# A change to a kernel

A Trainium2 kernel in raw Bass. Each change is traced through the code before it is run; then its result is given, and at the end why.

## The inputs

From the reference program:

~~~python
kernel_name = 'mk_gnn_resnorm_d2_gnn_r32_5ad580'
~~~

The reference program's inputs, by name, type and shape:

~~~text
x: float32 [3125, 64]
src: int32 [100000]
dst: int32 [100000]
edge_attr_16: float32 [100000, 16]
edge_type_4: int32 [100000]
L0_gnn_W1e: float32 [144, 64]
L0_gnn_b1e: float32 [64]
L0_gnn_W2e: float32 [64, 64]
L0_gnn_b2e: float32 [64]
L0_gnn_W1n: float32 [128, 64]
L0_gnn_b1n: float32 [64]
L0_gnn_W2n: float32 [64, 64]
L0_gnn_b2n: float32 [64]
L1_gnn_W0: float32 [4, 64, 64]
L1_gnn_root0: float32 [64, 64]
L1_gnn_b0: float32 [64]
L1_gnn_W1: float32 [4, 64, 64]
L1_gnn_root1: float32 [64, 64]
L1_gnn_b1: float32 [64]
L1_gnn_W2: float32 [4, 64, 64]
L1_gnn_root2: float32 [64, 64]
L1_gnn_b2: float32 [64]
~~~

## The kernel

This version passes the check below. Parts that the changes do not touch are left out, as marked.

~~~python
from contextlib import ExitStack
import concourse.bass as bass
from concourse import mybir
ALU = mybir.AluOpType
ACT = mybir.ActivationFunctionType
X_AXIS = mybir.AxisListType.X
F32 = mybir.dt.float32
BF16 = mybir.dt.bfloat16
I32 = mybir.dt.int32
U32 = mybir.dt.uint32
I16 = mybir.dt.int16
U16 = mybir.dt.uint16
P = 128
HID = 64
EPS = 1e-5
GT = 8
REC = HID + 4
ROW0, ROW1, PLACE, TYPE = HID, HID + 1, HID + 2, HID + 3
PER_BANK = 512 // REC
def gnn_kernel(nc, x, src, dst, edge_attr, edge_type, W1e, b1e, W2e, b2e, W1n, b1n, W2n, b2n,
               rel_w, rel_root, rel_b, out):
    N = x.shape[0]
    E, ED = edge_attr.shape
    R = rel_w[0].shape[0]
    NB = -(-N // P)
    NP = NB * P
    LAST = N - (NB - 1) * P
    EP = 125
    EC = E // EP
    EG = EC // GT
    TILES = (E + NB * (P - 1)) // P
    NG = -(-TILES // GT)
    QUADS = NG // 4
    GP = GT - 1
    LAST_TILES = TILES - (NG - 1) * GT
    BANKS = -(-NB // PER_BANK)
    CH = -(-NB // 4)
    LAYERS = 3
    assert EP * EC == E and EG % 2 == 0 and NG % 4 == 1 and GT * ED == P and R == 4
    recs = nc.dram_tensor("recs", [NG * GT * P, REC], F32, kind="Internal").ap()
    table0 = nc.dram_tensor("table0", [NP, HID], F32, kind="Internal").ap()
    table1 = nc.dram_tensor("table1", [NP * R, HID], F32, kind="Internal").ap()
    src_rows = nc.dram_tensor("src_rows", [NG, P], I16, kind="Internal").ap()
    recs_by_group = recs.rearrange("(g p j) w -> p g (j w)", p=P, j=GT)
    last_tile_src = recs.rearrange("(g p j) w -> g p j w", p=P, j=GT)[:, :, GT - 1, ROW0:ROW0 + 1]
    def chunk(c):
        return range(4 * c, min(4 * c + 4, NB))
    with ExitStack() as ctx:
        def sb(name, shape, dt=F32):
            return ctx.enter_context(nc.sbuf_tensor(name, shape, dt))
        def ps(name, shape, dt=F32):
            return ctx.enter_context(nc.psum_tensor(name, shape, dt))
        def sem(name):
            return ctx.enter_context(nc.semaphore(name))
# ... lines 55 to 57 left out
        before = sb("before", [P, P])
# ... lines 59 to 63 left out
        node_grid = sb("node_grid", [P, NB, P], I16)
# ... lines 65 to 74 left out
        w2n = sb("w2n", [HID, HID])
        b1n_c = sb("b1n_c", [HID, 1])
        b2n_c = sb("b2n_c", [HID, 1])
        w_rel = [sb(f"w_rel{l}", [HID, R + 1, HID]) for l in range(LAYERS)]
        b_rel = [sb(f"b_rel{l}", [P, HID]) for l in range(LAYERS)]
        xn = sb("xn", [P, NB, HID])
        x1 = sb("x1", [P, NB, HID])
# ... lines 82 to 88 left out
        arena2 = sb("arena2", [P, 8 * EC + 1664])
# ... lines 90 to 93 left out
        weight = arena2[:, 0:NG * GT * R].rearrange("p (t r) -> p t r", r=R)
        def edge_row(k, dt=F32):
            return arena2[0:EP, k * EC:(k + 1) * EC].bitcast(dt)
        src_i, dst_i, type_i, part_i = (edge_row(k, I32) for k in range(4))
        block_f, rank, slot_f = (edge_row(k) for k in range(4, 7))
        slot_i = edge_row(7, I32)
        mean_t = arena2[0:HID + 1, 0:NP]
        hidden = arena2[0:HID, NP:2 * NP]
        mean_n = arena2[:, 2 * NP:2 * NP + NB * (HID + 1)].rearrange("p (b w) -> p b w", b=NB)
        arena3 = sb("arena3", [P, 4 * EC])
        meta = arena3[0:EP, :].rearrange("p (e w) -> p e w", w=4)
        meta_i = meta.bitcast(I32)
        src_onehot = [arena3[:, s * NB * P // 2:(s + 1) * NB * P // 2].bitcast(BF16)
                      .rearrange("p (b e) -> p b e", b=NB) for s in range(2)]
        arena4 = sb("arena4", [P, NB * 3 * HID // 2])
        addr = arena4[0:EP, 0:EC].bitcast(I32)
        src_split = arena4[:].bitcast(BF16).rearrange("p (b k f) -> p b k f", b=NB, k=3)
# ... lines 111 to 117 left out
        off_i = sb("off_i", [P, GT], I32)
        offsets = sb("offsets", [1, NG * GT], I32)
        ea = [sb(f"ea{s}", [EP, P]) for s in range(2)]
        ea_t = [sb(f"ea_t{s}", [P, EP]) for s in range(2)]
        addr_out = [sb(f"addr_out{s}", [EP, GT], I32) for s in range(2)]
        rec_in = [sb(f"rec_in{s}", [P, GT, REC]) for s in range(4)]
        src_in = [sb(f"src_in{s}", [P, P], I16) for s in range(4)]
        src_cols = sb("src_cols", [NG, P], I32)
        src_cols16 = sb("src_cols16", [NG, P], I16)
        rows = [sb(f"rows{s}", [P, GP, HID]) for s in range(2)]
        src_row = [sb(f"src_row{s}", [P, 2 * HID]) for s in range(2)]
        src_t = [sb(f"src_t{s}", [HID, P]) for s in range(2)]
        by_type = [sb(f"by_type{s}", [P, R, HID]) for s in range(2)]
        onehot_b = [sb(f"onehot_b{s}", [P, GT, P], BF16) for s in range(2)]
        onehot = [sb(f"onehot{s}", [P, GT, P]) for s in range(2)]
        onehot_t = [sb(f"onehot_t{s}", [P, GT, P]) for s in range(2)]
        z = [sb(f"z{s}", [P, GT, HID]) for s in range(2)]
        msg = [sb(f"msg{s}", [P, GT, REC]) for s in range(2)]
        rec_out = [msg[s][0:EP, :, :] for s in range(2)]
        no_edge = rec_in[3]
        is_type = [sb(f"is_type{s}", [P, GT, R]) for s in range(2)]
        share = [sb(f"share{s}", [P, GT]) for s in range(2)]
        sums = ps("sums", [P, BANKS * 512])
        sums_v = sums[:].rearrange("p (a b) -> p a b", a=BANKS)
        work = [ps(f"work{k}", [P, 512]) for k in range(4)]
        turned = work[0][:].bitcast(BF16)
        src_ps = work[1]
        gathered_ps = [work[2 + s] for s in range(2)]
        def bank_blocks(c):
            return range(PER_BANK * c, min(PER_BANK * c + PER_BANK, NB))
        def bank_view(t, c, a, b):
            n = len(bank_blocks(c))
            return t[:, c, 0:n * REC].rearrange("p (i w) -> p i w", w=REC)[:, :, a:b]
# ... lines 151 to 153 left out
        weights_in = sem("weights_in")
        zeroed = sem("zeroed")
        rel_in = sem("rel_in")
        x_in = sem("x_in")
        edges_in = sem("edges_in")
        recs_blank = sem("recs_blank")
        dve_step = sem("dve_step")
# ... lines 161 to 180 left out
        rel_mm = sem("rel_mm")
# ... lines 182 to 200 left out
        src_cols_in = sem("src_cols_in")
        src_rows_stored = sem("src_rows_stored")
        src_onehot_made = sem("src_onehot_made")
        src_gathered = sem("src_gathered")
        src_out = sem("src_out")
        src_cols_cast = sem("src_cols_cast")
        src_turned = sem("src_turned")
        src_t_out = sem("src_t_out")
# ... lines 209 to 213 left out
        onehot_t_out = sem("onehot_t_out")
        terms_gathered = sem("terms_gathered")
# ... lines 216 to 219 left out
        def done(n, start=2):
            return n + 1 + start
        def reusable(n):
            return n + 1
        RECS = 4
        USES = [QUADS + 1, QUADS, QUADS, QUADS]
        ROWS_LAYER = [16 * (GP * 2 * QUADS + LAST_TILES), 16 * GP * 2 * QUADS]
        def rows_landed(l, i, u, nt):
            return ROWS_LAYER[u % 2] * l + 16 * GP * (2 * i + u // 2) + 16 * nt
        def groups(eng, body):
            with eng.Fori(0, QUADS) as i:
                for u in range(4):
                    body(i, u, GP)
            body(QUADS, 0, LAST_TILES)
        def staged_groups(eng, ahead, body, body_first=False, before=None):
            ahead(0, 0)
            with eng.Fori(0, QUADS) as i:
# ... lines 237 to 249 left out
        def _(sp):
            for t, a in ((dst_i, dst), (src_i, src), (type_i, edge_type)):
                sp.dma_start(t, a.rearrange("(p e) -> p e", p=EP)).then_inc(edges_in, 16)
            sp.wait_ge(zeroed, 1)
            sp.dma_start(xn[:, 0:NB - 1, :],
                         x[0:(NB - 1) * P, :].rearrange("(b p) f -> p b f", p=P)).then_inc(x_in, 16)
            sp.dma_start(xn[0:LAST, NB - 1, :], x[(NB - 1) * P:N, :]).then_inc(x_in, 16)
            attr = edge_attr.rearrange("(p e) f -> p (e f)", p=EP)
            def load_attr(g, s):
                sp.wait_ge(ea_turned, g + 1)
                sp.dma_start(ea[s][:], attr[:, bass.ds(g * P, P)]).then_inc(ea_in[s], 16)
            def store_table0(l):
                sp.wait_ge(src_terms_out, CH * (l + 1))
                sp.dma_start(table0.rearrange("(b p) f -> p b f", p=P), hn[:]).then_inc(table_stored, 16)
            store_table0(0)
            sp.wait_ge(off_ready, 1)
            sp.dma_start(offsets[0:1, :], off_i[0:NG, :]).then_inc(offsets_in, 16)
            with sp.Fori(0, EG // 2) as i:
                for s in range(2):
                    load_attr(2 * i + s, s)
            for s in range(2):
                sp.wait_ge(rec_stored[s], 16 * GT * (EG // 2))
            sp.dma_start(src_cols[:].bitcast(F32).unsqueeze(2), last_tile_src,
                         allow_slow_non_contiguous=True).then_inc(src_cols_in, 16)
            sp.wait_ge(src_cols_cast, 1)
            sp.dma_start(src_rows, src_cols16[:]).then_inc(src_rows_stored, 16)
            sp.wait_ge(src_rows_stored, 16)
            for l in range(2 * LAYERS):
                if 0 < l < LAYERS:
                    store_table0(l)
                if l >= LAYERS:
                    k = l - LAYERS
                    sp.wait_ge(y_out, NB * (k + 1))
                    sp.dma_start(table1.rearrange("(b p r) f -> p b (r f)", p=P, r=R),
                                 y_rows).then_inc(table_stored, 16)
                def load_group(i, u, nt, l=l):
                    g = 4 * i + u
                    sp.wait_ge(rec_used, done(l * NG + g - 4, RECS))
                    sp.dma_start(rec_in[u][:].rearrange("p j w -> p (j w)"),
                                 recs_by_group[:, bass.ds(g, 1), :].rearrange("p a w -> p (a w)")
                                 ).then_inc(rec_loaded[u], 16)
                    sp.dma_start(src_in[u][:], src_rows[bass.ds(g, 1), :].to_broadcast([P, P])
                                 ).then_inc(rec_loaded[u], 16)
                groups(sp, load_group)
            sp.wait_ge(normed, 2)
            sp.dma_start(out[0:(NB - 1) * P, :].rearrange("(b p) f -> p b f", p=P),
                         hn[:, 0:NB - 1, :]).then_inc(stored, 16)
            sp.dma_start(out[(NB - 1) * P:N, :], hn[0:LAST, NB - 1, :]).then_inc(stored, 16)
            sp.wait_ge(stored, 32)
        @block.gpsimd
        def _(pool):
# ... lines 301 to 319 left out
            for l in range(2 * LAYERS):
# ... lines 321 to 323 left out
                def gather(i, u, nt, l=l):
                    n = l * NG + 4 * i + u
                    s = u % 2
                    pool.wait_ge(rec_used, done(n - 2, RECS))
                    pool.wait_ge(rec_loaded[u], 32 * (l * USES[u] + i + 1))
                    pool.sem_inc(gather_go, 1)
                    for j in range(nt):
                        pool.indirect_dma_start(
                            rows[s][:, j, :], None, table,
                            bass.IndirectOffsetOnAxis(ap=rec_in[u][:, j, field:field + 1].bitcast(U32), axis=0)
                        ).then_inc(rows_in[s], 16)
                groups(pool, gather)
        @block.scalar
        def _(act):
# ... lines 338 to 348 left out
            act.dma_start(b2n_c[:], b2n.rearrange("(f a) -> f a", a=1)).then_inc(weights_in, 16)
            act.dma_start(recs_by_group, no_edge[:].rearrange("p j w -> p (j w)").unsqueeze(1)
                          .to_broadcast([P, NG, GT * REC])).then_inc(recs_blank, 16)
            for l in range(LAYERS):
                act.dma_start(w_rel[l][:, 0:R, :], rel_w[l].rearrange("r i o -> i r o")).then_inc(rel_in, 16)
                act.dma_start(w_rel[l][:, R, :], rel_root[l]).then_inc(rel_in, 16)
                act.dma_start(b_rel[l][:], rel_b[l].partition_broadcast(P)).then_inc(rel_in, 16)
            def turn_state(t):
                for c in range(CH):
                    w = P * len(chunk(c))
                    act.wait_ge(turn_mm, CH * t + c + 1)
                    act.copy(cat[0:HID, 512 * c:512 * c + w], work[c % 2][0:HID, 0:w]).then_inc(turn_out, 1)
            def source_terms(l):
                for c in range(CH):
                    n = len(chunk(c))
                    act.wait_ge(term_mm, CH * l + c + 1)
                    act.copy(hn[:, 4 * c:4 * c + n, :],
                             work[c % 4][:, 0:P * n].rearrange("p (b w) -> p b w", b=n)[:, :, 0:HID]
                             ).then_inc(src_terms_out, 1)
# ... lines 368 to 371 left out
            with act.Fori(0, EG // 2) as i:
                for s in range(2):
                    g = 2 * i + s
                    act.wait_ge(ea_turned, done(g))
                    act.wait_ge(term_e_mm, reusable(g))
                    act.copy(ea_t[s][:], work[s][:, 0:EP]).then_inc(ea_t_out, 1)
            for l in range(2 * LAYERS):
                if 0 < l < LAYERS:
                    source_terms(l)
                if l >= LAYERS:
# ... lines 382 to 387 left out
                    for b in range(NB):
                        act.wait_ge(rel_mm, NB * k + b + 1)
                        act.copy(y_rows[:, b, :], work[b % 4][:, 0:R * HID]).then_inc(y_out, 1)
                def one_hots(i, u, l=l):
                    n = l * NG + 4 * i + u
                    s = u % 2
                    if l <= LAYERS:
                        act.wait_ge(onehot_turned, done(n))
                        act.wait_ge(terms_gathered, reusable(n))
                        act.copy(onehot_t[s][:].rearrange("p j n -> p (j n)"), turned).then_inc(onehot_t_out, 1)
                    act.wait_ge(onehot_made, done(n))
                    act.wait_ge(summed, reusable(n))
                    act.copy(onehot[s][:], onehot_b[s][:]).then_inc(onehot_out, 1)
                def messages(i, u, nt, l=l):
                    n = l * NG + 4 * i + u
                    s = u % 2
                    if l >= LAYERS:
                        m = n - LAYERS * NG
                        act.wait_ge(src_turned, m + 1)
                        act.wait_ge(terms_gathered, reusable(n))
                        act.copy(src_t[s][:], gathered_ps[s][0:HID, HID:HID + P]).then_inc(src_t_out, 1)
                    if l < LAYERS:
                        act.wait_ge(z_ready, done(n))
                        act.activation(msg[s][:, :, 0:HID], z[s][:], ACT.Silu).then_inc(msg_ready, 1)
                staged_groups(act, one_hots, messages, body_first=l >= LAYERS)
                if l < LAYERS:
                    for c in range(CH):
                        w = P * len(chunk(c))
                        act.wait_ge(mean_turned, CH * l + c + 1)
                        act.copy(mean_t[:, 512 * c:512 * c + w], work[c % 2][0:HID + 1, 0:w]).then_inc(mean_t_out, 1)
                    for c in range(CH):
                        w = P * len(chunk(c))
                        act.wait_ge(agg_mm, CH * l + c + 1)
                        act.copy(cat[HID:P, 512 * c:512 * c + w], work[2 + c % 2][HID:P, 0:w]).then_inc(agg_out, 1)
                    for c in range(CH):
                        w = P * len(chunk(c))
# ... lines 424 to 430 left out
        def _(pe):
# ... lines 432 to 434 left out
            def turn_state(t, nodes):
                for c in range(CH):
                    if c >= 2:
                        pe.wait_ge(turn_out, CH * t + c - 1)
                    for m, b in enumerate(chunk(c)):
                        ins = pe.transpose(work[c % 2][0:HID, m * P:(m + 1) * P], nodes[:, b, :], ident[:])
                    ins.then_inc(turn_mm, 1)
            def terms(l):
                for c in range(CH):
                    if c >= 4:
                        pe.wait_ge(src_terms_out, CH * l + c - 3)
                        pe.wait_ge(dst_terms_out, CH * l + c - 3)
                    for m, b in enumerate(chunk(c)):
                        ins = pe.matmul(work[c % 4][:, m * P:(m + 1) * P], cat[0:HID, b * P:(b + 1) * P],
                                        w_ab[:], start=True, stop=True)
                    ins.then_inc(term_mm, 1)
# ... lines 451 to 453 left out
            pe.matmul(work[0][0:EP, 0:NB], before[0:EP, 0:EP], count[:], start=True, stop=True)
            pe.matmul(work[1][:, 0:NB], ones[0:EP, :], count[:], start=True, stop=True).then_inc(count_mm, 1)
            pe.wait_ge(dve_step, RANKED)
            pe.wait_ge(weights_in, 16 * (GT + 9))
# ... lines 458 to 462 left out
            with pe.Fori(0, EG // 2) as i:
                for s in range(2):
                    g = 2 * i + s
                    pe.wait_ge(ea_in[s], 16 * (i + 1))
                    pe.wait_ge(ea_t_out, reusable(g))
                    pe.transpose(work[s][:, 0:EP], ea[s][:], ident[0:EP, 0:EP]).then_inc(ea_turned, 1)
                    pe.wait_ge(ea_t_out, done(g))
                    pe.wait_ge(rec_made, 3 * g + 1)
                    pe.matmul(work[2 + s][0:EP, :], ea_t[s][:], we8[:].rearrange("p i f -> p (i f)"),
                              start=True, stop=True).then_inc(term_e_mm, 1)
            pe.wait_ge(offsets_in, 16)
            pe.wait_ge(consts_cast, 1)
            pe.wait_ge(rec_made, 3 * EG + 6)
            for l in range(2 * LAYERS):
# ... lines 477 to 482 left out
                if l >= LAYERS:
                    k = l - LAYERS
                    if k == 0:
                        pe.wait_ge(rel_in, 16 * 3 * LAYERS)
                        pe.wait_ge(state_ready, CH * LAYERS)
                        for c in range(-(-NB // 8)):
                            if c >= 2:
                                pe.wait_ge(back_out, c - 1)
                            for m, b in enumerate(range(8 * c, min(8 * c + 8, NB))):
                                ins = pe.transpose(work[c % 2][:, m * HID:(m + 1) * HID],
                                                   cat[0:HID, b * P:(b + 1) * P], ident[0:HID, 0:HID])
                            ins.then_inc(back_mm, 1)
                        pe.wait_ge(normed, 1)
                    else:
                        pe.wait_ge(layer_out, k)
                    turn_state(1 + k, x1 if k == 0 else hn)
                    pe.wait_ge(turn_out, CH * (2 + k))
                    for b in range(NB):
                        if b >= 4:
                            pe.wait_ge(y_out, NB * k + b - 3)
                            pe.wait_ge(root_out, NB * k + b - 3)
                        pe.matmul(work[b % 4][:, 0:(R + 1) * HID], cat[0:HID, b * P:(b + 1) * P],
                                  w_rel[k][:].rearrange("i r o -> i (r o)"), start=True, stop=True).then_inc(rel_mm, 1)
                    pe.wait_ge(y_out, NB * (k + 1))
                    pe.wait_ge(root_out, NB * (k + 1))
                pe.wait_ge(split_ready, l + 1)
                for a in range(BANKS):
                    pe.matmul(sums_v[:, a, :], zeros_b[:, 0:P], zeros_b[:], start=True, stop=True)
                def turn_one_hots(g, u, l=l):
                    n = l * NG + g
                    s = u % 2
                    if l > LAYERS:
                        return
                    pe.wait_ge(onehot_made, done(n))
                    pe.wait_ge(onehot_t_out, done(n - 1))
                    for j in range(GT):
                        ins = pe.transpose(turned[:, j * P:(j + 1) * P], onehot_b[s][:, j, :], ident_b[:])
                    ins.then_inc(onehot_turned, 1)
                def gather_sources(g, u, l=l):
                    n = l * NG + g
                    s = u % 2
                    pe.wait_ge(src_onehot_made, done(n))
                    pe.wait_ge(src_out, done(n - 1))
                    for b in range(NB):
                        ins = pe.matmul(src_ps[:, 0:3 * HID], src_onehot[s][:, b, :],
                                        src_split[:, b, :, :].rearrange("p k f -> p (k f)"),
                                        start=(b == 0), stop=(b == NB - 1))
                    ins.then_inc(src_gathered, 1)
                def tile_offsets(g):
                    loads[0] += 1
                    regs = [pe.alloc_register(f"off{loads[0]}_{j}") for j in range(GT)]
                    pe.load(regs, offsets[0:1, bass.ds(GT * g, GT)])
                    return regs, [pe.snap(r, min_val=0, max_val=512 * (BANKS - 1) + REC * (PER_BANK - 1))
                                  for r in regs]
                def gather_terms(g, u, l=l):
# ... lines 538 to 542 left out
                    if l <= LAYERS:
                        pe.wait_ge(onehot_t_out, done(n))
                        a, w = (0, HID) if l < LAYERS else (HID, R)
                        for j in range(GT):
# ... lines 547 to 550 left out
                    if l < LAYERS:
                        ins.then_inc(terms_gathered, 1)
                    else:
                        pe.wait_ge(src_out, done(n))
                        pe.transpose(gathered_ps[s][:, HID:HID + P], src_row[s][:], ident[:]).then_inc(src_turned, 1)
                def relate(g, u, l=l):
                    n = l * NG + g
                    s = u % 2
                    pe.wait_ge(src_t_out, n - LAYERS * NG + 1)
                    pe.matmul(gathered_ps[s][:, R * HID:2 * R * HID], src_t[s][:],
                              w_rel[l - LAYERS][:, 0:R, :].rearrange("i r o -> i (r o)"),
                              start=True, stop=True).then_inc(terms_gathered, 1)
                def add_up(g, u, l=l):
                    n = l * NG + g
                    s = u % 2
                    regs, off = tile_offsets(g)
                    pe.wait_ge(onehot_out, done(n))
                    pe.wait_ge(msg_ready, done(n))
                    w = REC if l < LAYERS else HID
                    for j in range(GT):
                        ins = pe.matmul(sums[:, bass.ds(off[j], w)], onehot[s][:, j, :], msg[s][:, j, 0:w],
                                        start=False, stop=True, skip_group_check=True)
                    ins.then_inc(summed, 1)
                    for r in regs:
                        pe.free_register(r)
# ... lines 576 to 599 left out
                if l < LAYERS:
# ... lines 601 to 607 left out
                    for c in range(CH):
# ... lines 609 to 612 left out
                        pe.matmul(work[2 + c % 2][:, 0:w], w2e[:], mean_t[:, 512 * c:512 * c + w],
                                  start=True, stop=True).then_inc(agg_mm, 1)
                    for c in range(CH):
                        w = P * len(chunk(c))
# ... lines 617 to 619 left out
                        pe.matmul(work[c % 2][0:HID, 0:w], w1n[:], cat[:, 512 * c:512 * c + w],
                                  start=True, stop=True).then_inc(hidden_mm, 1)
                    for c in range(CH):
                        w = P * len(chunk(c))
# ... lines 624 to 626 left out
                        pe.matmul(work[2 + c % 2][0:HID, 0:w], w2n[:], hidden[:, 512 * c:512 * c + w],
                                  start=True, stop=True).then_inc(delta_mm, 1)
        @block.vector
        def _(dve):
            steps = [0]
            def step(ins):
                steps[0] += 1
                ins.then_inc(dve_step, 1)
                dve.wait_ge(dve_step, steps[0])
# ... lines 636 to 651 left out
            def destination_terms(l):
                for c in range(CH):
                    dve.wait_ge(src_terms_out, CH * l + c + 1)
                    for m, b in enumerate(chunk(c)):
                        at = REC * (b % PER_BANK)
                        ins = dve.tensor_copy(dst_terms[:, b // PER_BANK, at:at + HID],
                                              work[c % 4][:, m * P + HID:(m + 1) * P])
                    ins.then_inc(dst_terms_out, 1)
# ... lines 660 to 699 left out
            def make_records(g, i, s, first):
                dve.wait_ge(term_e_mm, done(g))
                if not first:
                    dve.wait_ge(rec_stored[s], 16 * GT * i)
                dve.tensor_tensor(rec_out[s][:, :, 0:HID],
                                  work[2 + s][0:EP, :].rearrange("p (j f) -> p j f", j=GT),
                                  b1e_all[0:EP, :].unsqueeze(1).to_broadcast([EP, GT, HID]),
                                  ALU.add).then_inc(rec_made, 1)
                dve.tensor_copy(rec_out[s][:, :, HID:REC].bitcast(I32),
                                meta_i[:, bass.ds(GT * g, GT), :]).then_inc(rec_made, 1)
                dve.tensor_copy(addr_out[s][:], addr[:, bass.ds(GT * g, GT)]).then_inc(rec_made, 1)
            dve.sem_inc(rec_made, 6)
            for s in range(2):
# ... lines 713 to 716 left out
            dve.wait_ge(rec_made, 3 * EG + 6)
            for q in (onehot_made, src_onehot_made, src_out, z_ready, msg_ready):
                dve.sem_inc(q, 2)
            dve.sem_inc(rec_used, RECS)
            dve.wait_ge(src_cols_in, 16)
            dve.tensor_copy(src_cols16[:], src_cols[:]).then_inc(src_cols_cast, 1)
            def split(nodes):
                step(dve.tensor_copy(src_split[:, :, 0, :], nodes))
                step(dve.tensor_tensor(v, nodes, src_split[:, :, 0, :], ALU.subtract))
                step(dve.tensor_copy(src_split[:, :, 1, :], v))
                step(dve.tensor_tensor(v, v, src_split[:, :, 1, :], ALU.subtract))
                dve.tensor_copy(src_split[:, :, 2, :], v).then_inc(split_ready, 1)
            def norm(t, res):
                step(dve.tensor_reduce(stat[:, 0, :], v, X_AXIS, ALU.add))
                step(dve.tensor_scalar(stat[:, 0, :], stat[:, 0, :], 1.0 / HID, None, ALU.mult))
                step(dve.tensor_tensor(v, v, stat[:, 0, :].unsqueeze(2).to_broadcast([P, NB, HID]), ALU.subtract))
                step(dve.tensor_tensor(res[:], v, v, ALU.mult))
                dve.tensor_reduce(stat[:, 1, :], res[:], X_AXIS, ALU.add).then_inc(var_ready, 1)
                dve.wait_ge(sd_ready, t)
                step(dve.reciprocal(stat[:, 3, :], stat[:, 2, :]))
                dve.tensor_tensor(res[:], v, stat[:, 3, :].unsqueeze(2).to_broadcast([P, NB, HID]),
                                  ALU.mult).then_inc(normed, 1)
            for l in range(2 * LAYERS):
                if 0 < l < LAYERS:
                    destination_terms(l)
                if l >= LAYERS:
                    k = l - LAYERS
                    if k == 0:
                        for c in range(-(-NB // 8)):
                            n = min(8, NB - 8 * c)
                            dve.wait_ge(back_mm, c + 1)
                            dve.tensor_tensor(v[:, 8 * c:8 * c + n, :],
                                              work[c % 2][:, 0:n * HID].rearrange("p (b f) -> p b f", b=n),
                                              xn[:, 8 * c:8 * c + n, :], ALU.add).then_inc(back_out, 1)
                        dve.wait_ge(back_out, -(-NB // 8))
                        norm(1, x1)
                        dve.wait_ge(rel_in, 16 * 3 * LAYERS)
                    for b in range(NB):
                        dve.wait_ge(y_out, NB * k + b + 1)
                        dve.tensor_tensor(root[:, b, :], work[b % 4][:, R * HID:(R + 1) * HID], b_rel[k][:],
                                          ALU.add).then_inc(root_out, 1)
                dve.wait_ge(src_terms_out, CH * min(l + 1, LAYERS))
                split(hn[:] if l != LAYERS else x1[:])
                def one_hots(i, u, l=l):
# ... lines 761 to 767 left out
                    for j in range(GT):
                        ins = dve.tensor_scalar(onehot_b[s][:, j, :], iota_b[:], rec[:, j, PLACE:PLACE + 1], None,
                                                ALU.is_equal)
                    ins.then_inc(onehot_made, 1)
                    dve.wait_ge(src_gathered, reusable(n))
                    dve.tensor_tensor(src_onehot[s], src_in[u][:].unsqueeze(1).to_broadcast([P, NB, P]),
                                      node_grid[:],
                                      ALU.is_equal).then_inc(src_onehot_made, 1)
                def source_sum(i, u, l=l):
                    n = l * NG + 4 * i + u
                    s = u % 2
                    dve.wait_ge(src_gathered, done(n))
                    if l >= LAYERS:
                        dve.wait_ge(terms_gathered, reusable(n))
                    dve.tensor_reduce(src_row[s][:, 0:HID], src_ps[:, 0:3 * HID].rearrange("p (k f) -> p f k", k=3),
                                      X_AXIS, ALU.add).then_inc(src_out, 1)
                def messages(i, u, nt, l=l):
                    n = l * NG + 4 * i + u
                    s = u % 2
                    rec = rec_in[u]
                    types = rec[:, :, TYPE:TYPE + 1].to_broadcast([P, GT, R])
                    type_row = iota_r[:].unsqueeze(1).to_broadcast([P, GT, R])
                    dve.wait_ge(summed, reusable(n))
                    if l < LAYERS:
                        dve.tensor_tensor(msg[s][:, :, HID:REC], type_row, types, ALU.is_equal)
                        source_sum(i, u)
                        dve.wait_ge(rows_in[s], rows_landed(l, i, u, nt))
                        dve.wait_ge(msg_ready, reusable(n))
                        dve.tensor_tensor(z[s][:, 0:GP, :], rows[s][:], rec[:, 0:GP, 0:HID], ALU.add)
                        dve.wait_ge(src_out, done(n))
                        dve.tensor_tensor(z[s][:, GP, :], src_row[s][:, 0:HID], rec[:, GP, 0:HID],
                                          ALU.add).then_inc(rec_used, 1)
                        dve.wait_ge(terms_gathered, done(n))
                        dve.wait_ge(rec_used, done(n, RECS))
                        dve.tensor_tensor(z[s][:], z[s][:], gathered_ps[s][:].rearrange("p (j f) -> p j f", j=GT),
                                          ALU.add).then_inc(z_ready, 1)
                    else:
                        k = l - LAYERS
                        m = 4 * (n - LAYERS * NG)
                        slots = weight[:, bass.ds(GT * (n - l * NG), GT), :]
                        last = weight[:, bass.ds(GT * (n - l * NG) + GP, 1), :].rearrange("p a r -> p (a r)")
                        if k == 0:
                            dve.tensor_tensor(is_type[s][:], type_row, types, ALU.is_equal).then_inc(share_step, 1)
                            dve.wait_ge(share_step, m + 1)
                            dve.wait_ge(terms_gathered, done(n))
                            dve.tensor_tensor(slots, is_type[s][:],
                                              gathered_ps[s][:, 0:GT * R].rearrange("p (j r) -> p j r", j=GT),
                                              ALU.mult).then_inc(share_step, 1)
                        else:
                            dve.wait_ge(terms_gathered, done(n))
                            dve.sem_inc(share_step, 2)
                        dve.wait_ge(share_step, m + 2)
                        dve.tensor_tensor(by_type[s][:],
                                          gathered_ps[s][:, R * HID:2 * R * HID].rearrange("p (r f) -> p r f", r=R),
                                          last.unsqueeze(2).to_broadcast([P, R, HID]),
                                          ALU.mult).then_inc(z_ready, 1)
                        dve.tensor_reduce(share[s][:], slots, X_AXIS, ALU.add).then_inc(share_step, 1)
                        dve.wait_ge(z_ready, done(n))
                        dve.tensor_reduce(msg[s][:, GP, 0:HID], by_type[s][:].rearrange("p r f -> p f r"),
                                          X_AXIS, ALU.add).then_inc(share_step, 1)
                        dve.wait_ge(share_step, m + 3)
                        dve.wait_ge(rows_in[s], rows_landed(l, i, u, nt))
                        dve.tensor_tensor(msg[s][:, 0:GP, 0:HID], rows[s][:],
                                          share[s][:, 0:GP].unsqueeze(2).to_broadcast([P, GP, HID]),
                                          ALU.mult).then_inc(msg_ready, 1)
                        dve.wait_ge(msg_ready, done(n))
                        dve.sem_inc(rec_used, 1)
                staged_groups(dve, one_hots, messages, before=source_sum if l >= LAYERS else None)
                dve.wait_ge(summed, done(l * NG + NG - 1))
                if l < LAYERS:
# ... lines 838 to 876 left out
RANKED = 11
_L0 = ['L0_gnn_' + n for n in ('W1e', 'b1e', 'W2e', 'b2e', 'W1n', 'b1n', 'W2n', 'b2n')]
_INS = ['x', 'src', 'dst', 'edge_attr_16', 'edge_type_4'] + _L0 + [
    f'L1_gnn_{n}{l}' for n in ('W', 'root', 'b') for l in range(3)]
def kernel(**inputs):
# ... lines 882 to 887 left out
    for name in _INS:
        a = _np.ascontiguousarray(inputs[name])
        arrays[f"in_{name}_dram"] = a
        args.append(nc.dram_tensor(f"in_{name}_dram", a.shape, _mybir.dt.from_np(a.dtype), kind="ExternalInput").ap())
    out = nc.dram_tensor("out_0_dram", args[0].shape, _mybir.dt.float32, kind="ExternalOutput").ap()
# ... lines 893 to 896 left out
~~~

## The check

Each version is built for the chip and then run in the instruction-level simulator with its race detector on. The run must end, and the outputs must be finite and agree with the reference within bounds. A version can fail by a data race, a semaphore race, a deadlock, NaN or inf, wrong values, a read of memory that it has not written, or a refusal by the build. The simulator fills memory that was never written with NaN and refuses most reads of bytes that still belong to an earlier tile. The race detector takes semaphore waits and drains, with what follows from them, as order. Queue order serves between TensorE's matmuls and transposes, except in the row-tile case below; on another engine it does not order a compute instruction's write after an earlier compute instruction's read, whatever the distance. It also counts as data races, when nothing orders them, two engines on one PSUM bank and 32-partition quadrant, reads included; two matmuls from different row tiles of one tiling mode into one bank and quadrant; and two Pool instructions in which different Q7 cores both read or both write the same 16 partitions, the cores being counted from each operand's start partition. A wait on an engine's compute instruction covers its earlier compute instructions. Most reads of SBUF or PSUM bytes last written under another tensor's name are refused, padding included.

## Change 1, to the kernel above

~~~diff
--- before.py
+++ after.py
@@ -40,9 +40,9 @@
     recs = nc.dram_tensor("recs", [NG * GT * P, REC], F32, kind="Internal").ap()
     table0 = nc.dram_tensor("table0", [NP, HID], F32, kind="Internal").ap()
     table1 = nc.dram_tensor("table1", [NP * R, HID], F32, kind="Internal").ap()
-    src_rows = nc.dram_tensor("src_rows", [NG, P], I16, kind="Internal").ap()
+    src_rows = nc.dram_tensor("src_rows", [NG, 2, P], I16, kind="Internal").ap()
     recs_by_group = recs.rearrange("(g p j) w -> p g (j w)", p=P, j=GT)
-    last_tile_src = recs.rearrange("(g p j) w -> g p j w", p=P, j=GT)[:, :, GT - 1, ROW0:ROW0 + 1]
+    tile_src = recs.rearrange("(g p j) w -> g p j w", p=P, j=GT)[:, :, :, ROW0:ROW0 + 1]
     def chunk(c):
         return range(4 * c, min(4 * c + 4, NB))
     with ExitStack() as ctx:
@@ -75,7 +75,7 @@
         w2n = sb("w2n", [HID, HID])
         b1n_c = sb("b1n_c", [HID, 1])
         b2n_c = sb("b2n_c", [HID, 1])
-        w_rel = [sb(f"w_rel{l}", [HID, R + 1, HID]) for l in range(LAYERS)]
+        w_rel = [sb(f"w_rel{l}", [P, R + 1, HID]) for l in range(LAYERS)]
         b_rel = [sb(f"b_rel{l}", [P, HID]) for l in range(LAYERS)]
         xn = sb("xn", [P, NB, HID])
         x1 = sb("x1", [P, NB, HID])
@@ -121,16 +121,19 @@
         ea_t = [sb(f"ea_t{s}", [P, EP]) for s in range(2)]
         addr_out = [sb(f"addr_out{s}", [EP, GT], I32) for s in range(2)]
         rec_in = [sb(f"rec_in{s}", [P, GT, REC]) for s in range(4)]
-        src_in = [sb(f"src_in{s}", [P, P], I16) for s in range(4)]
-        src_cols = sb("src_cols", [NG, P], I32)
-        src_cols16 = sb("src_cols16", [NG, P], I16)
+        src_in = [sb(f"src_in{s}", [P, 1 + s % 2, P], I16) for s in range(4)]
+        src_cols = ea[0][0:NG, :].bitcast(I32)
+        src_cols16 = ea[1][0:NG, 0:P // 2].bitcast(I16)
         rows = [sb(f"rows{s}", [P, GP, HID]) for s in range(2)]
         src_row = [sb(f"src_row{s}", [P, 2 * HID]) for s in range(2)]
-        src_t = [sb(f"src_t{s}", [HID, P]) for s in range(2)]
-        by_type = [sb(f"by_type{s}", [P, R, HID]) for s in range(2)]
+        src_t = [sb(f"src_t{s}", [P, P]) for s in range(2)]
+        by_type = [sb(f"by_type{s}", [P, 1 + s, R, HID]) for s in range(2)]
         onehot_b = [sb(f"onehot_b{s}", [P, GT, P], BF16) for s in range(2)]
         onehot = [sb(f"onehot{s}", [P, GT, P]) for s in range(2)]
-        onehot_t = [sb(f"onehot_t{s}", [P, GT, P]) for s in range(2)]
+        onehot_ts = sb("onehot_ts", [P, 2, GT, P])
+        onehot_t = [onehot_ts[:, s, :, :] for s in range(2)]
+        src_onehot_2 = (onehot_ts[:].rearrange("p s j n -> p (s j n)")[:, 0:NB * P // 2].bitcast(BF16)
+                        .rearrange("p (b e) -> p b e", b=NB))
         z = [sb(f"z{s}", [P, GT, HID]) for s in range(2)]
         msg = [sb(f"msg{s}", [P, GT, REC]) for s in range(2)]
         rec_out = [msg[s][0:EP, :, :] for s in range(2)]
@@ -223,9 +226,13 @@
             return n + 1
         RECS = 4
         USES = [QUADS + 1, QUADS, QUADS, QUADS]
-        ROWS_LAYER = [16 * (GP * 2 * QUADS + LAST_TILES), 16 * GP * 2 * QUADS]
+        def by_dma(l, u):
+            return GP - 1 if l > LAYERS and u % 2 else GP
+        def rows_of_layer(l, s):
+            return 16 * (by_dma(l, s) * 2 * QUADS + (LAST_TILES if s == 0 else 0))
         def rows_landed(l, i, u, nt):
-            return ROWS_LAYER[u % 2] * l + 16 * GP * (2 * i + u // 2) + 16 * nt
+            before = sum(rows_of_layer(k, u % 2) for k in range(l))
+            return before + 16 * by_dma(l, u) * (2 * i + u // 2) + 16 * min(nt, by_dma(l, u))
         def groups(eng, body):
             with eng.Fori(0, QUADS) as i:
                 for u in range(4):
@@ -269,14 +276,20 @@
                     load_attr(2 * i + s, s)
             for s in range(2):
                 sp.wait_ge(rec_stored[s], 16 * GT * (EG // 2))
-            sp.dma_start(src_cols[:].bitcast(F32).unsqueeze(2), last_tile_src,
-                         allow_slow_non_contiguous=True).then_inc(src_cols_in, 16)
-            sp.wait_ge(src_cols_cast, 1)
-            sp.dma_start(src_rows, src_cols16[:]).then_inc(src_rows_stored, 16)
-            sp.wait_ge(src_rows_stored, 16)
+            def load_src_cols(m):
+                sp.dma_start(ea[0][0:NG, :].unsqueeze(2), tile_src[:, :, GT - 1 - m, :],
+                             allow_slow_non_contiguous=True).then_inc(src_cols_in, 16)
+            def store_src_rows(m):
+                sp.wait_ge(src_cols_cast, m + 1)
+                sp.dma_start(src_rows[:, m, :], src_cols16).then_inc(src_rows_stored, 16)
+                sp.wait_ge(src_rows_stored, 16 * (m + 1))
+            load_src_cols(0)
+            store_src_rows(0)
             for l in range(2 * LAYERS):
                 if 0 < l < LAYERS:
                     store_table0(l)
+                if l == 2:
+                    store_src_rows(1)
                 if l >= LAYERS:
                     k = l - LAYERS
                     sp.wait_ge(y_out, NB * (k + 1))
@@ -288,9 +301,12 @@
                     sp.dma_start(rec_in[u][:].rearrange("p j w -> p (j w)"),
                                  recs_by_group[:, bass.ds(g, 1), :].rearrange("p a w -> p (a w)")
                                  ).then_inc(rec_loaded[u], 16)
-                    sp.dma_start(src_in[u][:], src_rows[bass.ds(g, 1), :].to_broadcast([P, P])
+                    m = GT - by_dma(l, u)
+                    sp.dma_start(src_in[u][:, 0:m, :], src_rows[bass.ds(g, 1), 0:m, :].to_broadcast([P, m, P])
                                  ).then_inc(rec_loaded[u], 16)
                 groups(sp, load_group)
+                if l == 0:
+                    load_src_cols(1)
             sp.wait_ge(normed, 2)
             sp.dma_start(out[0:(NB - 1) * P, :].rearrange("(b p) f -> p b f", p=P),
                          hn[:, 0:NB - 1, :]).then_inc(stored, 16)
@@ -327,7 +343,7 @@
                     pool.wait_ge(rec_used, done(n - 2, RECS))
                     pool.wait_ge(rec_loaded[u], 32 * (l * USES[u] + i + 1))
                     pool.sem_inc(gather_go, 1)
-                    for j in range(nt):
+                    for j in range(min(nt, by_dma(l, u))):
                         pool.indirect_dma_start(
                             rows[s][:, j, :], None, table,
                             bass.IndirectOffsetOnAxis(ap=rec_in[u][:, j, field:field + 1].bitcast(U32), axis=0)
@@ -350,8 +366,10 @@
             act.dma_start(recs_by_group, no_edge[:].rearrange("p j w -> p (j w)").unsqueeze(1)
                           .to_broadcast([P, NG, GT * REC])).then_inc(recs_blank, 16)
             for l in range(LAYERS):
-                act.dma_start(w_rel[l][:, 0:R, :], rel_w[l].rearrange("r i o -> i r o")).then_inc(rel_in, 16)
-                act.dma_start(w_rel[l][:, R, :], rel_root[l]).then_inc(rel_in, 16)
+                for h in range(2):
+                    act.dma_start(w_rel[l][h * HID:(h + 1) * HID, 0:R, :],
+                                  rel_w[l].rearrange("r i o -> i r o")).then_inc(rel_in, 16)
+                act.dma_start(w_rel[l][0:HID, R, :], rel_root[l]).then_inc(rel_in, 16)
                 act.dma_start(b_rel[l][:], rel_b[l].partition_broadcast(P)).then_inc(rel_in, 16)
             def turn_state(t):
                 for c in range(CH):
@@ -394,7 +412,7 @@
                     if l <= LAYERS:
                         act.wait_ge(onehot_turned, done(n))
                         act.wait_ge(terms_gathered, reusable(n))
-                        act.copy(onehot_t[s][:].rearrange("p j n -> p (j n)"), turned).then_inc(onehot_t_out, 1)
+                        act.copy(onehot_t[s].rearrange("p j n -> p (j n)"), turned).then_inc(onehot_t_out, 1)
                     act.wait_ge(onehot_made, done(n))
                     act.wait_ge(summed, reusable(n))
                     act.copy(onehot[s][:], onehot_b[s][:]).then_inc(onehot_out, 1)
@@ -405,7 +423,8 @@
                         m = n - LAYERS * NG
                         act.wait_ge(src_turned, m + 1)
                         act.wait_ge(terms_gathered, reusable(n))
-                        act.copy(src_t[s][:], gathered_ps[s][0:HID, HID:HID + P]).then_inc(src_t_out, 1)
+                        h = HID * (GT - by_dma(l, u))
+                        act.copy(src_t[s][0:h, :], gathered_ps[s][0:h, HID:HID + P]).then_inc(src_t_out, 1)
                     if l < LAYERS:
                         act.wait_ge(z_ready, done(n))
                         act.activation(msg[s][:, :, 0:HID], z[s][:], ACT.Silu).then_inc(msg_ready, 1)
@@ -483,7 +502,7 @@
                 if l >= LAYERS:
                     k = l - LAYERS
                     if k == 0:
-                        pe.wait_ge(rel_in, 16 * 3 * LAYERS)
+                        pe.wait_ge(rel_in, 16 * 4 * LAYERS)
                         pe.wait_ge(state_ready, CH * LAYERS)
                         for c in range(-(-NB // 8)):
                             if c >= 2:
@@ -502,7 +521,7 @@
                             pe.wait_ge(y_out, NB * k + b - 3)
                             pe.wait_ge(root_out, NB * k + b - 3)
                         pe.matmul(work[b % 4][:, 0:(R + 1) * HID], cat[0:HID, b * P:(b + 1) * P],
-                                  w_rel[k][:].rearrange("i r o -> i (r o)"), start=True, stop=True).then_inc(rel_mm, 1)
+                                  w_rel[k][0:HID, :, :].rearrange("i r o -> i (r o)"), start=True, stop=True).then_inc(rel_mm, 1)
                     pe.wait_ge(y_out, NB * (k + 1))
                     pe.wait_ge(root_out, NB * (k + 1))
                 pe.wait_ge(split_ready, l + 1)
@@ -523,10 +542,12 @@
                     s = u % 2
                     pe.wait_ge(src_onehot_made, done(n))
                     pe.wait_ge(src_out, done(n - 1))
-                    for b in range(NB):
-                        ins = pe.matmul(src_ps[:, 0:3 * HID], src_onehot[s][:, b, :],
-                                        src_split[:, b, :, :].rearrange("p k f -> p (k f)"),
-                                        start=(b == 0), stop=(b == NB - 1))
+                    for m in range(GT - by_dma(l, u)):
+                        source_nodes = src_onehot_2 if m else src_onehot[s]
+                        for b in range(NB):
+                            ins = pe.matmul(src_ps[:, m * 3 * HID:(m + 1) * 3 * HID], source_nodes[:, b, :],
+                                            src_split[:, b, :, :].rearrange("p k f -> p (k f)"),
+                                            start=(b == 0), stop=(b == NB - 1))
                     ins.then_inc(src_gathered, 1)
                 def tile_offsets(g):
                     loads[0] += 1
@@ -557,9 +578,12 @@
                     n = l * NG + g
                     s = u % 2
                     pe.wait_ge(src_t_out, n - LAYERS * NG + 1)
-                    pe.matmul(gathered_ps[s][:, R * HID:2 * R * HID], src_t[s][:],
-                              w_rel[l - LAYERS][:, 0:R, :].rearrange("i r o -> i (r o)"),
-                              start=True, stop=True).then_inc(terms_gathered, 1)
+                    for m in range(GT - by_dma(l, u)):
+                        half = slice(m * HID, (m + 1) * HID)
+                        ins = pe.matmul(gathered_ps[s][:, (1 - m) * R * HID:(2 - m) * R * HID], src_t[s][half, :],
+                                        w_rel[l - LAYERS][half, 0:R, :].rearrange("i r o -> i (r o)"),
+                                        start=True, stop=True)
+                    ins.then_inc(terms_gathered, 1)
                 def add_up(g, u, l=l):
                     n = l * NG + g
                     s = u % 2
@@ -718,8 +742,10 @@
             for q in (onehot_made, src_onehot_made, src_out, z_ready, msg_ready):
                 dve.sem_inc(q, 2)
             dve.sem_inc(rec_used, RECS)
-            dve.wait_ge(src_cols_in, 16)
-            dve.tensor_copy(src_cols16[:], src_cols[:]).then_inc(src_cols_cast, 1)
+            def cast_src_cols(m):
+                dve.wait_ge(src_cols_in, 16 * (m + 1))
+                dve.tensor_copy(src_cols16, src_cols).then_inc(src_cols_cast, 1)
+            cast_src_cols(0)
             def split(nodes):
                 step(dve.tensor_copy(src_split[:, :, 0, :], nodes))
                 step(dve.tensor_tensor(v, nodes, src_split[:, :, 0, :], ALU.subtract))
@@ -739,6 +765,8 @@
             for l in range(2 * LAYERS):
                 if 0 < l < LAYERS:
                     destination_terms(l)
+                if l == 1:
+                    cast_src_cols(1)
                 if l >= LAYERS:
                     k = l - LAYERS
                     if k == 0:
@@ -750,7 +778,7 @@
                                               xn[:, 8 * c:8 * c + n, :], ALU.add).then_inc(back_out, 1)
                         dve.wait_ge(back_out, -(-NB // 8))
                         norm(1, x1)
-                        dve.wait_ge(rel_in, 16 * 3 * LAYERS)
+                        dve.wait_ge(rel_in, 16 * 4 * LAYERS)
                     for b in range(NB):
                         dve.wait_ge(y_out, NB * k + b + 1)
                         dve.tensor_tensor(root[:, b, :], work[b % 4][:, R * HID:(R + 1) * HID], b_rel[k][:],
@@ -770,16 +798,20 @@
                                                 ALU.is_equal)
                     ins.then_inc(onehot_made, 1)
                     dve.wait_ge(src_gathered, reusable(n))
-                    dve.tensor_tensor(src_onehot[s], src_in[u][:].unsqueeze(1).to_broadcast([P, NB, P]),
-                                      node_grid[:],
-                                      ALU.is_equal).then_inc(src_onehot_made, 1)
+                    for m in range(GT - by_dma(l, u)):
+                        ins = dve.tensor_tensor(src_onehot_2 if m else src_onehot[s],
+                                                src_in[u][:, m:m + 1, :].to_broadcast([P, NB, P]), node_grid[:],
+                                                ALU.is_equal)
+                    ins.then_inc(src_onehot_made, 1)
                 def source_sum(i, u, l=l):
+                    m = GT - by_dma(l, u)
                     n = l * NG + 4 * i + u
                     s = u % 2
                     dve.wait_ge(src_gathered, done(n))
                     if l >= LAYERS:
                         dve.wait_ge(terms_gathered, reusable(n))
-                    dve.tensor_reduce(src_row[s][:, 0:HID], src_ps[:, 0:3 * HID].rearrange("p (k f) -> p f k", k=3),
+                    dve.tensor_reduce(src_row[s][:, 0:m * HID].rearrange("p (m f) -> p m f", m=m),
+                                      src_ps[:, 0:m * 3 * HID].rearrange("p (m k f) -> p m f k", m=m, k=3),
                                       X_AXIS, ALU.add).then_inc(src_out, 1)
                 def messages(i, u, nt, l=l):
                     n = l * NG + 4 * i + u
@@ -805,7 +837,8 @@
                         k = l - LAYERS
                         m = 4 * (n - LAYERS * NG)
                         slots = weight[:, bass.ds(GT * (n - l * NG), GT), :]
-                        last = weight[:, bass.ds(GT * (n - l * NG) + GP, 1), :].rearrange("p a r -> p (a r)")
+                        nd = by_dma(l, u)
+                        last = weight[:, bass.ds(GT * (n - l * NG) + nd, GT - nd), :].rearrange("p a r -> p (a r)")
                         if k == 0:
                             dve.tensor_tensor(is_type[s][:], type_row, types, ALU.is_equal).then_inc(share_step, 1)
                             dve.wait_ge(share_step, m + 1)
@@ -817,18 +850,21 @@
                             dve.wait_ge(terms_gathered, done(n))
                             dve.sem_inc(share_step, 2)
                         dve.wait_ge(share_step, m + 2)
-                        dve.tensor_tensor(by_type[s][:],
-                                          gathered_ps[s][:, R * HID:2 * R * HID].rearrange("p (r f) -> p r f", r=R),
-                                          last.unsqueeze(2).to_broadcast([P, R, HID]),
+                        rows_by_type = by_type[s][:].rearrange("p m r f -> p (m r) f")[:, 0:(GT - nd) * R, :]
+                        dve.tensor_tensor(rows_by_type,
+                                          gathered_ps[s][:, (nd - GP + 1) * R * HID:2 * R * HID]
+                                          .rearrange("p (r f) -> p r f", f=HID),
+                                          last.unsqueeze(2).to_broadcast([P, (GT - nd) * R, HID]),
                                           ALU.mult).then_inc(z_ready, 1)
                         dve.tensor_reduce(share[s][:], slots, X_AXIS, ALU.add).then_inc(share_step, 1)
                         dve.wait_ge(z_ready, done(n))
-                        dve.tensor_reduce(msg[s][:, GP, 0:HID], by_type[s][:].rearrange("p r f -> p f r"),
+                        dve.tensor_reduce(msg[s][:, nd:GT, 0:HID],
+                                          rows_by_type.rearrange("p (m r) f -> p m f r", r=R),
                                           X_AXIS, ALU.add).then_inc(share_step, 1)
                         dve.wait_ge(share_step, m + 3)
                         dve.wait_ge(rows_in[s], rows_landed(l, i, u, nt))
-                        dve.tensor_tensor(msg[s][:, 0:GP, 0:HID], rows[s][:],
-                                          share[s][:, 0:GP].unsqueeze(2).to_broadcast([P, GP, HID]),
+                        dve.tensor_tensor(msg[s][:, 0:nd, 0:HID], rows[s][:, 0:nd, :],
+                                          share[s][:, 0:nd].unsqueeze(2).to_broadcast([P, nd, HID]),
                                           ALU.mult).then_inc(msg_ready, 1)
                         dve.wait_ge(msg_ready, done(n))
                         dve.sem_inc(rec_used, 1)
~~~

### Trace

1. Hunks in order.
   - `src_rows` becomes `[NG, 2, P]`; `last_tile_src` becomes `tile_src` over all eight tiles of a group.
   - `w_rel` goes from 64 to 128 partitions.
   - `src_in` gets two rows for odd slots. `src_cols` and `src_cols16` move into `ea[0]` and `ea[1]`. `src_t` becomes `[P, P]`, and `by_type[1]` doubles. `onehot_t` becomes two views of `onehot_ts`, which `src_onehot_2` also overlays.
   - `by_dma`, `rows_of_layer` and `rows_landed` replace `ROWS_LAYER`.
   - SP: `load_src_cols` and `store_src_rows` run twice; `load_group` loads m rows.
   - Pool: fewer gathers. ACT: four `rel_in` DMAs per layer, and `src_t` copied with h partitions.
   - PE: `rel_in` threshold 16·4·3; root matmul on `w_rel[k][0:HID]`; m loops in `gather_sources` and `relate`.
   - DVE: two casts, an m loop for the one-hots, a wider `source_sum`, a wider `by_type` product and reduction.

2. `by_dma(l, u)` is 6 only for l = 4, 5 with odd u, and 7 otherwise. `GT - by_dma` is therefore 2 for those groups and 1 elsewhere. With l = 0..3 every m loop makes one trip, as before.

3. Do the row counts agree? For s = 1 at l = 5, `before` is 4·16·7·2·QUADS + 16·6·2·QUADS. Pool issues 7 gathers per odd group in layers 0..3 and 6 in layer 4, with 2·QUADS odd groups per layer. At i = 0, u = 3 of layer 4 the target within the layer is 16·6·1 + 16·6 = 192, which is two groups of six. Even slots keep 7, and the last group adds `LAST_TILES`. The counts match.

4. Is `ea[0]` free when `load_src_cols(0)` writes it? SP first waits `rec_stored[s]` for all records. Those stores follow `rec_made`, which follows `term_e_mm`, which follows the PE transposes reading `ea`. The cast into `ea[1]` waits `src_cols_in` 16, which follows the same chain. Ordered.

5. Second round. After layer 0, SP issues `load_src_cols(1)`; it had already waited `src_cols_cast` 1 and `src_rows_stored` 16, so `ea[0]` has been read by the cast and `ea[1]` by the store. DVE at l = 1 waits `src_cols_in` 32, which needs both DMAs, and the first had already finished. SP at l = 2 waits `src_cols_cast` 2, incremented by DVE at l = 1. No cycle: the load needs only SP to have issued layer 0's loads. `src_rows[:, 1, :]` is first read at l = 4, after SP's wait for `src_rows_stored` 32; reads in flight at l = 2 touch row 0 only.

6. `rel_in`: two DMAs for the halves, one for root, one for bias make 4 per layer and 12 in all, which is 16·4·3. Both waits use that total, and both printed readers of `w_rel` lie behind PE's wait. Upper-half entries at index R stay unwritten, and `relate` reads only `0:R`.

7. `src_onehot_2` overlays `onehot_ts`. NB·64 fp32 words must fit in 2·8·128 = 2048; four BANKS (8 PSUM banks less 4 for `work`) bound NB by 28, giving 1792. `onehot_t` is written and read only for l ≤ 3. DVE leaves layer 3 by `dve.wait_ge(summed, done(l * NG + NG - 1))`, and the last `add_up` on PE comes after the term gathers, so the old readers are covered. Within layers 4 and 5 DVE rewrites it every second group after `src_gathered ≥ n+1`, which means group n−2 is read. Both names resolve to the tensor `onehot_ts`. The order of the bodies in `staged_groups` is partly left out and is not relied on further.

8. `gather_sources` with m = 0, 1 writes `src_ps` columns 0:192 and 192:384 of one bank. Each group runs to its end before the next `start=True` clears the bits. All NB matmuls use 128 rows, so they share one row tile and queue order serves.

9. Do the tile orders match? m = 0 is tile 7 and m = 1 is tile 6, by `GT - 1 - m`. `source_sum` puts m = 0 in `src_row` columns 0:64 and m = 1 in 64:128. The transpose gives partitions 0:64 and 64:128, and ACT copies h = 128 of them. `relate` sends m = 0 to columns 256:512 and m = 1 to 0:256. `last` takes weight slots 6, 7; `rows_by_type` reads from column (6−7+1)·256 = 0, so tile 6 comes first and then tile 7, into `msg[:, 6:8]`. The values are arranged correctly.

10. `relate`, first trip with two sources: l = 4, i = 0, u = 1, s = 1. The matmuls are

   `src_t[s][half, :]` against `w_rel[l - LAYERS][half, 0:R, :]`, into `gathered_ps[s][:, (1 - m) * R * HID:(2 - m) * R * HID]`.

   For m = 0, `half` is partitions 0:64; for m = 1 it is 64:128. Each has K = 64 and M = 128, N = 256. The Trainium skill's TensorE page takes the row tile from where the operands start in SBUF, so these are row tiles 0 and 64 of one mode.

11. Where do they land? `gathered_ps[1]` is `work[3]`, `[P, 512]` fp32, that is 2048 bytes per partition: one bank. m = 0 writes bytes 1024:2048 and m = 1 bytes 0:1024 of that bank, on all 128 partitions and so in all four quadrants. Is disjointness of columns enough? The Trainium skill's PSUM page says two TensorE writes from different row tiles of one tiling mode into one bank and quadrant collide, and the check counts such a pair as a race when nothing orders them.

12. Does anything separate the two? The only wait in `relate` is `pe.wait_ge(src_t_out, n - LAYERS * NG + 1)`, ahead of the loop. `ins.then_inc(terms_gathered, 1)` comes after it, on the second matmul only. Between m = 0 and m = 1 there is no increment, wait or drain, and queue order does not serve across row tiles of one mode. The pair is unordered in every odd group of layers 4 and 5.

13. Could the passing version already hold such a pair? Its `relate` issued one matmul on partitions 0:64, and the other printed 64-row matmuls, on `cat[0:HID]`, also start at 0. The pair is new.

14. Remaining places. `tensor_reduce` in `source_sum` has input `[P, 2, 64, 3]` and output `[P, 2, 64]`, matching. `by_type[1]` flattened has 2·R = 8 rows, matching 512 columns. `src_in[u][:, 1:2, :]` exists for odd u. SBUF per partition grows by 512 bytes in `src_in` and 1024 in `by_type`, less 768 freed, a small sum.

15. Weighing: semaphore counts, tile order and the overlays hold. One fault is certain on every schedule: the two `relate` matmuls from row tiles 0 and 64 write one PSUM bank with nothing between them. It is met first in group 1 of layer 4, and nothing earlier was found to fail. The forecast is that the race detector will report a PSUM data race.

Verdict before the run: it fails with a data race (chance of passing: 4 in 100).

### Result

The version failed with a data race.

~~~text
PsumBankConflict: PSUM bank conflict (core 0): PE WRITE(work3) and the earlier PE WRITE(work3) both use PSUM bank 7, partitions 0-31, and nothing orders them: the earlier instruction is PE instruction #20670 and engine PE is only synchronized with PE instructions through #20669. PSUM collision: two Tensor Engine matmuls from different row tiles (stationary operands at SBUF partitions 0 and 64, tiling mode 64x128) write the same PSUM bank quadrant (partitions 0-127 and 0-127) without ordering. The PE array runs different row tiles of one tiling mode concurrently; on trn2 this is NRT error 1004 (PSUM_COLLISION) at 4 or more fp32 columns per matmul and silently wrong sums at 1-2 columns.
Prior Instruction I-9186 :  PE Matmult wait:S[src_t_out]>=R[PE_tmp_9183] out=[dt.float32@work3_set+256:[[512, 128], [1, 256]]] in=[dt.float32@w_rel1_set:[[320, 64], [1, 256]], dt.float32@src_t1_set:[[128, 64], [1, 128]]] start_tensor_calc=True stop_tensor_calc=True tile_size=(64, 128) tile_position=(0, 0) 
Current Instruction I-9187 :  PE Matmult out=[dt.float32@work3_set:[[512, 128], [1, 256]]] in=[dt.float32@w_rel1_set+20480:[[320, 64], [1, 256]], dt.float32@src_t1_set+8192:[[128, 64], [1, 128]]] start_tensor_calc=True stop_tensor_calc=True tile_size=(64, 128) tile_position=(64, 0)  update:S[terms_gathered]++1
~~~

## Trying a fix

Steps 10 to 12 found this fault: I-9186 (w_rel1, src_t1 from partition 0) and I-9187 (offsets +20480 and +8192, partition 64) both write work3, PSUM bank 7, synchronized only through #20669. A counted wait in relate keeps both halves and the DVE product that spans them.

~~~diff
--- before.py
+++ after.py
@@ -183,4 +183,5 @@
         normed = sem("normed")
         rel_mm = sem("rel_mm")
+        half_related = sem("half_related")
         y_out = sem("y_out")
         root_out = sem("root_out")
@@ -584,4 +585,9 @@
                                         w_rel[l - LAYERS][half, 0:R, :].rearrange("i r o -> i (r o)"),
                                         start=True, stop=True)
+                        if m + 1 < GT - by_dma(l, u):
+                            ins.then_inc(half_related, 1)
+                            pe.wait_ge(half_related, n - LAYERS * NG + 1)
+                    if by_dma(l, u) == GP:
+                        pe.sem_inc(half_related, 1)
                     ins.then_inc(terms_gathered, 1)
                 def add_up(g, u, l=l):
~~~

The first matmul of each pair now raises half_related on completion, and the second is issued only after that count. Groups with one source raise it by a sequencer increment, so the count is n - LAYERS * NG + 1 in every group; terms_gathered keeps its single increment. New risks are one more semaphore, an instruction receiving its increment after a sequencer increment was emitted, and a later fault that the collision hid. The counts and orders checked elsewhere make a pass likely. Chance of passing: 84 in 100.

The patched version passed the check.

The run confirms that a counted wait on `half_related` separates the two matmuls, and that the increments of `pe.sem_inc` keep its count in step; the patched version was not run on a chip. The calls of `relate` are among the left-out lines, so the printed code alone does not show that it runs once per group, in order, from layer 3 on, as the count needs. The patch cures the fault with no more order than the shared bank needs. It gives up the overlap of the two row tiles. `work[0]`, which `turned` no longer uses after layer 3, could likely take one half if DVE's product were split.

## Why change 1 failed

The deciding rule is that different row tiles of one tiling mode must not write one PSUM bank and quadrant unordered. It stands in the Trainium skill's PSUM page, and disjoint columns do not help.

Before the change `relate` issued one 64-row matmul per group, so it had no pair to order.

A run on a chip would be harmed: the PSUM page reports error 1004 at 4 or more columns, and each matmul has 256 (not run on a chip).

The trace in hindsight. The forecast was right and by the true cause: steps 10 to 12 named the row tiles, the bank and the missing wait, as the message does.

One side remark is false. Step 13: "the other printed 64-row matmuls, on `cat[0:HID]`". The `w2n` matmul on `hidden` also has 64 rows; it starts at partition 0 too, so the finding stands.

The recounted numbers hold: 192 in step 3, 12 DMAs in step 6, 1792 of 2048 in step 7, 512 + 1024 − 768 bytes in step 14.

Step 7 noted that the order of the bodies in `staged_groups` is partly left out. The patched version leaves the `src_rows` and `src_onehot_2` changes as they were, and it passes, which supports steps 5 and 7 in the simulator only.

To carry over. When two TensorE matmuls of one tiling mode use different row tiles, such as operands that start at partitions 0 and 64, check that they write different PSUM banks or quadrants, or that something orders them; disjoint columns of one bank do not suffice.
